# A change to a kernel

A Trainium2 kernel in raw Bass. Each change is traced through the code before it is run; then its result is given, and at the end why.

## The inputs

From the reference program:

~~~python
kernel_name = 'mk_pixart_resid_d2_seqx_r8_bb6ec2'
~~~

The reference program's inputs, by name, type and shape:

~~~text
x: float32 [32, 64, 128]
cond_1024: float32 [32, 128]
ctx_1024: float32 [32, 64, 128]
L0_xcond_W_attn: float32 [64, 256]
L0_xcond_b_attn: float32 [64]
L0_xcond_W_comb: float32 [128, 256]
L0_xcond_b_comb: float32 [128]
L0_xcond_W_ih: float32 [128, 128]
L0_xcond_b_ih: float32 [128]
L0_xcond_W_hh: float32 [128, 128]
L0_xcond_b_hh: float32 [128]
L0_xcond_W_out: float32 [128, 128]
L0_xcond_b_out: float32 [128]
L0_ffn_router_w: float32 [64, 128]
L0_ffn_e_bias: float32 [64]
L0_ffn_Wg: float32 [64, 128, 64]
L0_ffn_Wu: float32 [64, 128, 64]
L0_ffn_Wd: float32 [64, 64, 128]
L0_ffn_SWg: float32 [128, 128]
L0_ffn_SWu: float32 [128, 128]
L0_ffn_SWd: float32 [128, 128]
L1_xcond_attn1_wq: float32 [128, 1024]
L1_xcond_attn1_wk: float32 [128, 1024]
L1_xcond_attn1_wv: float32 [128, 1024]
L1_xcond_attn1_wo: float32 [1024, 128]
L1_xcond_attn1_bo: float32 [128]
L1_xcond_attn2_wq: float32 [128, 1024]
L1_xcond_attn2_wk: float32 [128, 1024]
L1_xcond_attn2_wv: float32 [128, 1024]
L1_xcond_attn2_wo: float32 [1024, 128]
L1_xcond_attn2_bo: float32 [128]
L1_xcond_ff_w1: float32 [128, 1024]
L1_xcond_ff_b1: float32 [1024]
L1_xcond_ff_w2: float32 [512, 128]
L1_xcond_ff_b2: float32 [128]
L1_xcond_norm1_w: float32 [128, 256]
L1_xcond_norm1_b: float32 [256]
L1_xcond_norm2_w: float32 [128, 256]
L1_xcond_norm2_b: float32 [256]
L1_xcond_norm3_w: float32 [128, 256]
L1_xcond_norm3_b: float32 [256]
L1_ffn_weight: float32 [128, 128]
L1_ffn_disha: float32 [64, 128]
~~~

## The kernel

This version passes the check below. Parts that the changes do not touch are left out, as marked.

~~~python
from contextlib import ExitStack
import concourse.bass as bass
from concourse import mybir
F32 = mybir.dt.float32
F16 = mybir.dt.float16
ALU = mybir.AluOpType
ACT = mybir.ActivationFunctionType
AX_X = mybir.AxisListType.X
P = 128
EPS = 1e-5
HALVES = ((0, 0), (0, 1), (1, 0))
SPLIT = 4097.0
WSCALE = 16.0
TAKEN = -3.0e38
IDLE_GAPS = 4
EXACT_OPS = 17
class Tally:
    def __init__(self, engine, sem, per):
        self.engine, self.sem, self.per = engine, sem, per
        self.base, self.n = 0, 0
    def resume(self, k):
        self.base = k * self.per
    def round(self, k):
        assert self.n in (0, self.per), (self.n, self.per)
        self.base, self.n = k * self.per, 0
    def end(self):
        assert self.n == self.per, (self.n, self.per)
    def mark(self, ins):
        ins.then_inc(self.sem, 1)
        self.n += 1
    def settle(self, ins):
        self.mark(ins)
        self.engine.wait_ge(self.sem, self.base + self.n)
def build(nc, ins, out):
    B, T, D = ins["x"].shape
    L = ins["ctx_1024"].shape[1]
    E, _, I = ins["L0_ffn_Wg"].shape
    TL = P // B
    NT = T // TL
    CH = 4
    TPC = NT // CH
    SPC = T // CH
    CT = SPC * B
    PAIRS = E // 2
    NPAIR = B // 2
    G = 8
    GE = E // G
    TOPG = 4
    DH = 64
    H = ins["L1_xcond_attn1_wq"].shape[1] // DH
    HP = H // 2
    FC = ins["L1_xcond_ff_w2"].shape[0] // P
    assert D == P and L == 64 and I == 64 and CT == 512 and H == 16 and TPC == 4
    ctx = ExitStack()
    with ctx:
        def sb(name, shape, dt=F32):
            return ctx.enter_context(nc.sbuf_tensor(name, shape, dt))
        def sem(name):
            return ctx.enter_context(nc.semaphore(name))
# ... lines 60 to 93 left out
        M = [sb(f"M{a}", [P, 2, H, P], F16) for a in range(2)]
        wv = sb("wv", [P, 2, 2, H * DH], F16)
        wo = [sb(f"wo{a}", [P, HP, P]) for a in range(2)]
        bo_row = [sb(f"bo_row{a}", [1, P]) for a in range(2)]
# ... lines 98 to 135 left out
        def xn2_half(m, x):
            return xn2_halves[:, bass.ds(m * 2 * CT + x * CT, CT)]
        stats = sb("stats", [P, TPC, 6])
        mv = sb("mv", [P, TPC, 2])
# ... lines 140 to 163 left out
        def feed(x, big, x3, xn, xnT, few, banks):
            t = {"th": big[:, 0:FC * CT].rearrange("p (c n) -> p c n", n=CT),
                 "hid": big[:, FC * CT:].rearrange("p (c n) -> p c n", n=CT), "x3": x3, "xn": xn, "xnT": xnT}
            t["stats"], t["mv"], t["rstd"] = (few[:, a:b] for a, b in ((0, 6 * TPC), (6 * TPC, 8 * TPC), (8 * TPC, 9 * TPC)))
            t["stats"] = t["stats"].rearrange("p (t n) -> p t n", n=6)
            t["mv"] = t["mv"].rearrange("p (t n) -> p t n", n=2)
            t["down_bank"], t["norm_bank"], t["last_bank"] = banks
            return t
        def tiles(v):
            return v.rearrange("p (t d) -> p t d", d=P)
        few = sfc[:, :, :].rearrange("p n e -> p (n e)")
        G_copy = ex[:, 2, :]
        feeds = {"A": feed("A", wd_f, x1c, xn2c[:, :, :], xn2T, few[:, 0:9 * TPC], (6, 0, 3)),
                 "B": feed("B", wu_f, tiles(wg_f[:, 0:CT]), tiles(wg_f[:, CT:2 * CT]), wg_f[:, 2 * CT:3 * CT],
                           few[:, 9 * TPC:18 * TPC], (7, 1, 4))}
        def up_banks(u):
            return u % 3, 3 + u % 3
        SLOTS = 4
        landing = thcb[:, :, :, :].rearrange("p a b n -> p (a b) n")
        halves_of = [[wg[:, 4 * c:4 * c + 4, x, :] for x in range(2)] for c in range(8)]
        halves_of.append([swgu[:, :, x, :] for x in range(2)])
        halves_of += [[wu[:, 4 * c:4 * c + 4, x, :] for x in range(2)] for c in range(8)]
        SHARED = 8
        WEIGHTS = len(halves_of)
        def landed(eng, c):
            eng.wait_ge(s[f"landed{c % SLOTS}"], 16 * (c // SLOTS + 1 + (c % SLOTS == SHARED % SLOTS and c >= SHARED)))
        def landing_view(c):
            return landing[:, c % SLOTS, 0:2 * P if c == SHARED else CT].rearrange("p (n d) -> p n d", d=P)
        def stream(x, gv, pp, po):
            g16 = gv[:, 0:2048].bitcast(F16).rearrange("p (x b h q) -> p x b h q", x=2, b=2, q=64)
            t = {"G": g16, "V": gv[:, 2048:4096].rearrange("p (b h d) -> p b h d", b=2, d=P),
                 "Pm": pp[:, 0:1024].rearrange("p (b h k) -> p b h k", b=2, k=64),
                 "Pn": pp[:, 1024:2048].rearrange("p (b h k) -> p b h k", b=2, k=64),
                 "PT": po[:, 0:1024].rearrange("p (b r d) -> p b r d", b=2, d=P),
                 "OT": po[:, 1024:2048].rearrange("p (h b q) -> p h b q", b=2, q=64)}
            few = thcb[:, 0 if x == "A" else 1, :, :].rearrange("p a b -> p (a b)")
            for n, name in enumerate(("x2s", "ctx32", "xin", "r1", "nrm", "h32", "h", "c")):
                t[name] = few[:, n * P:(n + 1) * P]
            for name in ("h", "c"):
                t[name] = t[name].bitcast(F16).rearrange("p (x d) -> p x d", x=2)
            for name, n in (("st", 6), ("mv", 2), ("rstd", 1)):
                t[name] = sb(f"{x}_{name}_sb", [P, n])
            for name in ("amax", "asum"):
                t[name] = sb(f"{x}_{name}_sb", [P, 2, HP])
            t["norm_bank"], t["W_bank"] = (6, 0) if x == "A" else (2, 1)
            t["G_banks"] = (2, 3, 6, 7) if x == "A" else (2, 3, 4, 5)
            t["pool_G"] = 2 if x == "A" else None
            t["dve_G"] = 3 if x == "A" else 4
            t["pool_P"] = (0, 1) if x == "A" else (0,)
            return t
        enc_f = encC[:, :, :, :].rearrange("p x j d -> p (x j d)").bitcast(F32)
        streams = {"A": stream("A", wg_f, wd_f[:, 0:2048], wd_f[:, 2048:4096]),
                   "B": stream("B", wu_f, xnT, enc_f)}
        ps = ctx.enter_context(nc.psum_tensor("ps", [P, 8, 512], F32))
        s = {n: sem(n) for n in (
            "ident_ready", "consts_ready", "waited_apart", "pick_ready", "x_in", "rnn_w_in", "ctx_in", "moe_w_in", "weights_hi", "weights_lo",
            *(f"landed{i}" for i in range(4)), "att_w_in", "qk_in", "norm_in", "out_stored",
            "setup_ps", "setup_dve", "setup_act", "split_hi", "dve_setup", "den0_ready", "xn_ready", "pool_chain", "exact_ready",
            "xnc_ready", "logits_ready", "nmax_ready", "exp_ready", "diag_ready", "eT_ready", "eb_hi", "eb_lo",
            "comb_ps_ready", "comb_ready", "hn_ready", "h_ready", "rnn_dve",
            "wout_ps", "flags_ready", "cnt_ready", "stats_ready", "rstd_ready", "norm_ready", "tr_ready",
            "x1T_ready", "xn2_next_ready", "xn2T_ready", "router_ps", "ez_ready", "coef_ready", "coefT_ps", "coefT_ready",
            "pro_dve", "gu_ps", "cb_ps", "th_ready", "cb_ready", "gu_ready", "hid_ready", "y_ready", "x2_ready",
            "unit_dve",
            "vbd_zero", "wv_in", "wv_split",
            *(f"{x}_{y}" for x in "AB" for y in (
                "slices", "ctx_split", "x2_ps", "stats", "rstd", "norm", "nT_ps", "h32", "h_hi", "h_lo", "G_ps", "G_hi", "G_lo",
                "V_ps", "V_sb", "S_ps", "sub", "exp", "rsum", "P_pool", "PT_ps", "PT_sb", "O_ps", "O_dve", "O_act",
                "W_ps", "done", "dve", "pool")),
            "A_G_copy", "A_G_pool", "B_P_dve",
            "f_up", "f_gelu", "f_hid", "f_dve", "f_pool", "f_out",
            *(f"f_{x}_{y}" for x in "AB" for y in ("stats", "rstd", "norm", "nT", "hT", "down", "nT2", "n2", "last")))}
        def apart(eng):
            eng.sem_inc(s["waited_apart"], 1)
        def bank(i):
            return ps[:, i, :]
        def step_banks(k):
            return (7, 6, 5, 4) if first(k) else (6, 6, 6, 6)
        def first(k):
            return isinstance(k, int) and k == 0
        COMB, ET, HN = (slice(2 * L + i * B, 2 * L + (i + 1) * B) for i in range(3))
        groups = []
        def tr(in_):
            return ("t", in_)
        groups.append(("rnn_w_in", [(0, tr(raw_attn[:, 0:D])), (L, tr(raw_attn[:, 0:D])),
                                    (2 * L, tr(raw_attn[:, D:])), (3 * L, tr(raw_attn[:, D:]))],
                       w_attnT[:, :, :].rearrange("p a b -> p (a b)"), None))
        groups.append(("rnn_w_in", [(0, tr(raw_comb[:, 0:D])), (P, tr(raw_comb[:, D:])), (2 * P, tr(raw_ih[:, :])),
                                    (3 * P, tr(raw_hh[:, :]))], w_T[:, :, :].rearrange("p a b -> p (a b)"), None))
        groups.append(("rnn_w_in", [(0, tr(raw_out[:, :])), (P, tr(raw_ffn[:, :])), (2 * P, tr(raw_cond[:, :])),
                                    (2 * P + B, tr(raw_router[:, :]))], w_T2[:, :], None))
        for g in range(4):
            groups.append(("ctx_in", [(i * P, tr(ctx_tok[:, 4 * g + i, :])) for i in range(4)],
                           ctxT[:, g * 512:(g + 1) * 512], None))
        for g in range(4):
            groups.append(("none", [(i * P, ("m", ctxT[:, (4 * g + i) * P:(4 * g + i + 1) * P], w_T[:, 1, :]))
                                    for i in range(4)],
                           tuple(encC[:, x, 4 * g:4 * g + 4, :] for x in range(2)), 3 + g))
        for g in range(4):
            groups.append(("xn_ready", [(i * P, tr(xn[:, 4 * g + i, :])) for i in range(4)],
                           xnT[:, g * 512:(g + 1) * 512], None))
        N_RNN = len(groups)
        for w in range(4):
# ... lines 267 to 270 left out
        for a in range(2):
            for g in range(4):
                heads = range(8 * (g // 2) + g % 2, 8 * (g // 2) + 8, 2)
                groups.append(("none", [((h % 8 // 2) * P, ("m", big[64 * (h % 2):64 * (h % 2) + 64, 2 * a, h // 2, :],
                                                       big[64 * (h % 2):64 * (h % 2) + 64, 2 * a + 1, h // 2, :]))
                                        for h in heads],
                               tuple(M[a][:, x, heads[0]:heads[0] + 7:2, :] for x in range(2)), N_RNN + 8 - 1))
        n_norm = len(groups)
        groups.append(("norm_in", [(j * B, ("m", norm_w[:, j // 2, (j % 2) * P:(j % 2 + 1) * P], condT))
                                   for j in range(6)], ss[:, :, :].rearrange("p a b -> p (a b)"), 2))
        N_SETUP = len(groups)
        def splits(g):
            return isinstance(groups[g][2], tuple)
        setup_sem = ["setup_dve" if splits(g) or g >= N_RNN and g % 2 else "setup_act" for g in range(N_SETUP)]
        setup_count = [setup_sem[:g + 1].count(setup_sem[g]) for g in range(N_SETUP)]
        split_count = [sum(splits(i) for i in range(g + 1)) for g in range(N_SETUP)]
        def evacuated(eng, g):
            eng.wait_ge(s[setup_sem[g]], setup_count[g])
        def all_evacuated(eng, g):
            for name in ("setup_dve", "setup_act"):
                if name in setup_sem[:g + 1]:
                    eng.wait_ge(s[name], setup_sem[:g + 1].count(name))
        def setup_bank(g):
            return bank(g % 8 if g < N_RNN else (g - N_RNN) % 4)
        LATE = {2 * i: N_RNN + i for i in range(N_SETUP - N_RNN)}
        LATE_OUT = {gap + (gap % 4 == 0): g for gap, g in LATE.items()}
        SPLITS = {**{4 * c + 3: c for c in range(SHARED + 1)}, **{56 + i: SHARED + 1 + i for i in range(8)}}
        def width(items):
            last, what = items[-1]
            n = what[1].shape[0] if what[0] == "t" else what[2].shape[-1]
            return last + n
        def evac_split(dve, g):
            hi, lo = groups[g][2]
            src = setup_bank(g).rearrange("p (a b) -> p a b", b=P)
            dve.wait_ge(s["setup_ps"], g + 1)
            nc.vector.tensor_copy(hi, src).then_inc(s["split_hi"], 1)
            dve.wait_ge(s["split_hi"], split_count[g])
            nc.vector.tensor_tensor(lo, src, hi, ALU.subtract).then_inc(s[setup_sem[g]], 1)
        def evac(eng, copy, g):
            dst = groups[g][2]
            eng.wait_ge(s["setup_ps"], g + 1)
            copy(dst, setup_bank(g)[:, 0:width(groups[g][1])]).then_inc(s[setup_sem[g]], 1)
        GAPS = IDLE_GAPS * SPC
        STOPS = {40: 0, 44: 1, 48: 2, 52: 3, 56: "sum", 57: "count", 58: "keep", 60: "scales"}
        PRO = {0: "project", 1: "residual", 2: "stats", 5: "norm", 6: "x1T", 7: "xn2T", 9: "router",
               **{gap: ("route", i) for i, gap in enumerate(g for g in range(10, 26) if g % IDLE_GAPS)}, 26: "coefT"}
        UNITS = PAIRS + 1
        U0 = 28
        unit_gap = [U0 + 2 * min(n, PAIRS - 1) for n in range(UNITS)]
        END_GAP = unit_gap[-1] + 6
        def units_at(gap, m, tail, delay=0):
            return [(chunk, n) for chunk, g in ((tail, gap + GAPS), (m, gap)) if chunk is not None
                    for n in range(UNITS) if unit_gap[n] + delay == g]
        def others(m, n):
            if isinstance(m, int) and m == 0 and n < 2:
                return None
            return m * UNITS + n - (1 if n else 0)
        def stages(eng, stage):
            stage(0, None, None, True)
            stage(1, 0, None, True)
            with eng.Fori(0, CH - 2) as j:
                stage(j + 2, j + 1, j, True)
            stage(CH, CH - 1, CH - 2, False)
            stage(CH + 1, None, CH - 1, False)
        def gaps_of(m, tail):
            return range(GAPS if m is not None or tail is None else END_GAP - GAPS + 1)
        ROUNDS = NPAIR // 2
        def turns(eng, score, output):
            def cycle(cur, prev):
                score("B", prev, norm=("A", cur), ended=("A", prev))
                score("A", cur, soft=("B", prev))
                output("B", prev, soft=("A", cur))
                output("A", cur, norm=("B", cur), ended=("B", prev))
            def body(i, before):
                cycle((i, 0), before)
                cycle((i, 1), (i, 0))
            body(0, None)
            with eng.Fori(0, ROUNDS - 1) as j:
                body(j + 1, (j, 1))
            cycle(None, (ROUNDS - 1, 1))
        def number(c):
            return 2 * c[0] + c[1]
        block = ctx.enter_context(nc.Block())
        @block.sync
        def _(sp):
            xv = ins["x"].rearrange("b (n t) d -> t b n d", t=TL)
            for tl in range(TL):
                sp.dma_start(xtok[tl * B:(tl + 1) * B, :, :], xv[tl]).then_inc(s["x_in"], 16)
            for a in range(2):
                sp.dma_start(ctx_tok[a * L:(a + 1) * L, :, :],
                             ins["ctx_1024"].rearrange("(j a) l d -> a l j d", a=2)[a]).then_inc(s["ctx_in"], 16)
            for a in range(2):
                for j, w in enumerate(("wq", "wk")):
                    sp.dma_start(raw_qk[:, 2 * a + j, :], ins[f"L1_xcond_attn{a + 1}_{w}"]).then_inc(s["qk_in"], 16)
            for a in range(2):
                sp.dma_start(wv32[:, a, :], ins[f"L1_xcond_attn{a + 1}_wv"]).then_inc(s["wv_in"], 16)
            sp.dma_start(swd[:, :], ins["L0_ffn_SWd"]).then_inc(s["moe_w_in"], 16)
            evacuated(sp, 6)
            for c in range(WEIGHTS):
                if c >= SLOTS:
                    sp.wait_ge(s["weights_lo"], c - SLOTS + 1)
                if c == SHARED + 1:
                    all_evacuated(sp, N_SETUP - 1)
                place, arrived = landing_view(c), s[f"landed{c % SLOTS}"]
                if c == SHARED:
                    for n, name in enumerate(("L0_ffn_SWg", "L0_ffn_SWu")):
                        sp.dma_start(place[:, n, :], ins[name]).then_inc(arrived, 16)
                else:
                    w, c0 = ("L0_ffn_Wg", c) if c < SHARED else ("L0_ffn_Wu", c - SHARED - 1)
                    sp.dma_start(landing[:, c % SLOTS, :].rearrange("p (e i) -> p e i", i=I),
                                 ins[w].rearrange("e h i -> h e i")[:, 8 * c0:8 * c0 + 8, :]).then_inc(arrived, 16)
            for a in range(2):
                sp.dma_start(wd[a * I:(a + 1) * I, :, :],
                             ins["L0_ffn_Wd"].rearrange("(n a) i h -> a i n h", a=2)[a]).then_inc(s["moe_w_in"], 16)
            for a in range(2):
                for half in range(2):
                    view = ins[f"L1_xcond_attn{a + 1}_wo"].rearrange("(r A s d) n -> A s d r n", A=2, s=2, d=DH)
                    for t in range(2):
                        sp.dma_start(wo[a][half * DH:(half + 1) * DH, t::2, :], view[half, t])\
                          .then_inc(s["att_w_in"], 16)
                sp.dma_start(bo_row[a][:, :], ins[f"L1_xcond_attn{a + 1}_bo"].unsqueeze(0)).then_inc(s["att_w_in"], 16)
# ... lines 392 to 401 left out
        ATT_DMAS = 2 * (4 + 1) + 4
        RNN_DMAS = 15
        MOE_DMAS = 3
        NORM_DMAS = 6
        @block.gpsimd
        def _(pool):
            chain = [0]
            def settle(ins_):
                chain[0] += 1
                ins_.then_inc(s["pool_chain"], 1)
                pool.wait_ge(s["pool_chain"], chain[0])
# ... lines 413 to 443 left out
            def pool_chunk(k, c):
                c0 = c * TPC
                def tok(t):
                    return t[:, bass.ds(c0, TPC), :]
                def col(v):
                    return v[:, bass.ds(c0, TPC)].unsqueeze(2).broadcast_to([P, TPC, P])
                qh, ql, p, w, t, u, e = (ex[:, i, :].rearrange("p (n d) -> p n d", d=P) for i in range(7))
                q = tok(xn)
# ... lines 452 to 480 left out
            def unit(m, n):
                done = m * UNITS + n
                pool.wait_ge(s["gu_ready"], done + 1)
                if n < PAIRS:
                    pool.wait_ge(s["cb_ready"], m * PAIRS + n + 1)
                if others(m, n) is not None:
                    pool.wait_ge(s["y_ready"], others(m, n))
                other = cbs[:, n % 2, :] if n < PAIRS else k_shared.broadcast_to([P, CT])
                nc.gpsimd.tensor_tensor(hid[:, n % 2, :], gu[:, n % 2, :], other, ALU.mult)\
                  .then_inc(s["hid_ready"], 1)
            def stage(k, m, tail, recur):
                for gap in gaps_of(m, tail):
                    if m is not None and PRO.get(gap) == "stats":
                        t = Tally(pool, s["rstd_ready"], 2)
                        t.round(m)
                        pool.wait_ge(s["stats_ready"], m + 1)
                        t.settle(nc.gpsimd.tensor_tensor(rstd[:, :], mv[:, :, 1], k_eps.broadcast_to([P, TPC]), ALU.add))
                        t.mark(nc.gpsimd.tensor_tensor(rstd[:, :], rstd[:, :], k_rsqrt.broadcast_to([P, TPC]), ALU.pow))
                    for chunk, n in units_at(gap, m, tail, 1):
                        unit(chunk, n)
            stages(pool, stage)
            pool.wait_ge(s["gu_ps"], CH * UNITS)
            nc.gpsimd.memset(streams["A"]["V"], 0.0).then_inc(s["vbd_zero"], 1)
            pool.wait_ge(s["vbd_zero"], 2)
            def norm_part(x, c):
                if c is None:
                    return
                t, (i, a) = streams[x], c
                tally = tallies[x]
                if a == 0:
                    tally.round(i)
                for n in ((0, 1) if a == 0 else (2,)):
                    pool.wait_ge(s[f"{x}_stats"], 3 * i + n + 1)
                    tally.settle(nc.gpsimd.tensor_tensor(t["rstd"][:, :], t["mv"][:, 1:2], k_eps, ALU.add))
                    nc.gpsimd.tensor_tensor(t["rstd"][:, :], t["rstd"][:, :], k_rsqrt, ALU.pow)\
                      .then_inc(s[f"{x}_rstd"], 1)
                if a == 0:
                    pool.wait_ge(s[f"{x}_slices"], 2 * i + 2)
                    nc.gpsimd.tensor_tensor(t["c"][:, 1, :], t["ctx32"][:, :], t["c"][:, 0, :], ALU.subtract)\
                      .then_inc(s[f"{x}_ctx_split"], 1)
            def soft_part(x, c):
                if c is None:
                    return
                t, q = streams[x], number(c)
                for b in t["pool_P"]:
                    pool.wait_ge(s[f"{x}_rsum"], 2 * q + b + 1)
                    nc.gpsimd.tensor_tensor(t["Pn"][:, b], t["Pm"][:, b],
                                            t["asum"][:, b, :].unsqueeze(2).broadcast_to([P, HP, 64]), ALU.mult)\
                      .then_inc(s[f"{x}_P_pool"], 1)
            def g_low(x, c):
                if c is not None and streams[x]["pool_G"] is not None:
                    t, g = streams[x], streams[x]["pool_G"]
                    pool.wait_ge(s[f"{x}_G_copy"], number(c) + 1)
                    lo, hi = (t["G"][:, n, :, 4 * g:4 * g + 4, :].rearrange("p b h q -> p h b q") for n in (1, 0))
                    nc.gpsimd.tensor_tensor(lo, G_copy.rearrange("p (h b q) -> p h b q", h=4, b=2), hi, ALU.subtract)\
                      .then_inc(s[f"{x}_G_pool"], 1)
            def score(x, c, norm=None, soft=None, ended=None):
                g_low(x, c)
                output(x, c, norm, soft, ended)
            def output(x, c, norm=None, soft=None, ended=None):
                if norm:
                    norm_part(*norm)
                if soft:
                    soft_part(*soft)
# ... lines 545 to 557 left out
        def _(act):
# ... lines 559 to 573 left out
            for n in range(3):
                act.dma_start(norm_b[:, 2 * n:2 * n + 2],
                              ins[f"L1_xcond_norm{n + 1}_b"].rearrange("(c p) -> p c", p=P),
                              allow_slow_non_contiguous=True).then_inc(s["norm_in"], 16)
            copy = nc.scalar.copy
            def setup(g):
                evac(act, copy, g)
            for g in range(N_RNN):
                if setup_sem[g] == "setup_act":
                    setup(g)
            def rnn_exp(k, st):
                t = k * SPC + st
                act.wait_ge(s["nmax_ready"], t + 1)
                nc.scalar.activation(e_sb[:, :], bank(step_banks(k)[0])[0:B, 0:2 * L], ACT.Exp, bias=nmax[:, :],
                                     accum_out=esum[:, :]).then_inc(s["exp_ready"], 1)
            def rnn_tanh(k, st):
                t = k * SPC + st
                act.wait_ge(s["hn_ready"], t + 1)
                nc.scalar.activation(Hc[:, st, :], bank(step_banks(k)[3])[:, HN], ACT.Tanh, bias=bh[:, :])\
                  .then_inc(s["h_ready"], 1)
            def xn_chunk(k):
                if not first(k):
                    act.wait_ge(s["hn_ready"], k * SPC)
                nc.scalar.copy(xnc[:, :], xnT[:, bass.ds(k * CT, CT)]).then_inc(s["xnc_ready"], 1)
            def part(m, p):
                if p == "x1T":
                    act.wait_ge(s["tr_ready"], 2 * m + 1)
                    act.wait_ge(s["wv_split"], 1)
                    nc.scalar.copy(xT[:, :, bass.ds(m * SPC, SPC)].rearrange("p b t -> p t b"),
                                   bank(7).rearrange("p (t b) -> p t b", b=B)).then_inc(s["x1T_ready"], 1)
                elif p == "router":
                    act.wait_ge(s["router_ps"], m + 1)
                    nc.scalar.activation(ez[:, :, :], bank(7)[:, 0:TPC * E].rearrange("p (n e) -> p n e", e=E),
                                         ACT.Exp, scale=-1.0).then_inc(s["ez_ready"], 1)
            def unit(m, n):
                if n == 0:
                    act.wait_ge(s["coefT_ps"], m + 1)
                    if not first(m):
                        act.wait_ge(s["cb_ps"], m * PAIRS)
                    nc.scalar.copy(coefT[:, :], bank(7)[:, 0:256].bitcast(F16)).then_inc(s["coefT_ready"], 1)
                done = m * UNITS + n
                act.wait_ge(s["gu_ps"], done + 1)
# ... lines 616 to 646 left out
            evacuated(act, 2)
            nc.scalar.copy(Hc[:, SPC - 1, :], condT).then_inc(s["h_ready"], 1)
            all_evacuated(act, N_RNN - 1)
            stages(act, stage)
            act.wait_ge(s["x2_ready"], CH)
            act.wait_ge(s["vbd_zero"], 2)
            xT_f = xT[:, :, :].rearrange("p b t -> p (b t)")
            def slices(x, c):
                if c is not None and c[1] == 0:
                    t, pair = streams[x], c[0] * 2 + (x == "B")
                    nc.scalar.copy(t["x2s"][:, :], xT_f[:, bass.ts(pair, P)]).then_inc(s[f"{x}_slices"], 1)
                    nc.scalar.copy(t["ctx32"][:, :], ctxT[:, bass.ts(pair, P)])
                    nc.scalar.copy(t["c"][:, 0, :], ctxT[:, bass.ts(pair, P)]).then_inc(s[f"{x}_slices"], 1)
            def exps(x, c, b):
                if c is not None:
                    t = streams[x]
                    act.wait_ge(s[f"{x}_sub"], 2 * number(c) + b + 1)
                    nc.scalar.activation(t["Pm"][:, b], t["Pm"][:, b], ACT.Exp, scale=1.0 / DH ** 0.5)\
                      .then_inc(s[f"{x}_exp"], 1)
            def score(x, c, norm=None, soft=None, ended=None):
                t = streams[x]
                if norm:
                    slices(*norm)
                for g in range(4):
                    if c is not None:
                        act.wait_ge(s[f"{x}_G_ps"], 4 * number(c) + g + 1)
                        nc.scalar.copy(t["G"][:, 0, :, 4 * g:4 * g + 4, :].rearrange("p b h q -> p h b q"),
                                       bank(t["G_banks"][g]).rearrange("p (h b q) -> p h b q", h=4, b=2)).then_inc(s[f"{x}_G_hi"], 1)
                        if g == t["pool_G"]:
                            nc.scalar.copy(G_copy, bank(t["G_banks"][g])).then_inc(s[f"{x}_G_copy"], 1)
                    if soft and g in (1, 3):
                        exps(*soft, g // 2)
                if c is not None:
                    act.wait_ge(s[f"{x}_V_ps"], number(c) + 1)
                    for b in range(2):
                        for A in range(2):
                            src = ps[64 * b:64 * b + 64, 2:4, :].rearrange("p k (r a x) -> p (k r) a x", a=2, x=2 * DH)
                            nc.scalar.copy(
                                t["V"][64 * A:64 * A + 64, b, :, 64 * A:64 * A + 64].rearrange("p (r t) x -> p r t x", t=2),
                                src[:, :, A, :].rearrange("p r (t x) -> p r t x", t=2)).then_inc(s[f"{x}_V_sb"], 1)
            def output(x, c, norm=None, soft=None, ended=None):
                t = streams[x]
                if norm:
                    slices(*norm)
                if c is not None:
                    for b in range(2):
                        act.wait_ge(s[f"{x}_PT_ps"], 2 * number(c) + b + 1)
                        nc.scalar.copy(t["PT"][:, b], bank(6 + b).rearrange("p (r x) -> p r x", x=P))\
                          .then_inc(s[f"{x}_PT_sb"], 1)
                if soft:
                    exps(*soft, 0)
                    exps(*soft, 1)
                if c is not None:
                    act.wait_ge(s[f"{x}_O_ps"], 2 * number(c) + 2)
                    nc.scalar.copy(t["OT"][:, HP // 2:, :, :].rearrange("p h b q -> p (h b q)"), bank(7)).then_inc(s[f"{x}_O_act"], 1)
            turns(act, score, output)
            with act.Fori(0, CH // 2) as j:
                for u in range(2 * FC):
                    x, c = "AB"[u // FC], u % FC
                    act.wait_ge(s["f_up"], (j * 2 * FC + u) * 2 + 2)
                    nc.scalar.activation(feeds[x]["th"][:, c, :], bank(up_banks(u)[1]), ACT.Gelu,
                                         bias=b1c[:, FC + c:FC + c + 1]).then_inc(s["f_gelu"], 1)
                for x in "AB":
                    act.wait_ge(s[f"f_{x}_nT2"], j + 1)
                    nc.scalar.copy(feeds[x]["xnT"], bank(feeds[x]["norm_bank"])).then_inc(s[f"f_{x}_n2"], 1)
        @block.vector
        def _(dve):
            V = nc.vector
            chain = [0]
            def settle(ins_):
                chain[0] += 1
                ins_.then_inc(s["dve_setup"], 1)
                dve.wait_ge(s["dve_setup"], chain[0])
# ... lines 720 to 747 left out
            def split(hi, lo, a, t, u):
                settle(V.tensor_scalar(t, a, SPLIT, None, mul))
                settle(V.tensor_tensor(u, t, a, sub))
                settle(V.tensor_tensor(hi, t, u, sub))
                settle(V.tensor_tensor(lo, a, hi, sub))
# ... lines 753 to 771 left out
            def setup(g):
                if splits(g):
                    evac_split(dve, g)
                else:
                    evac(dve, V.tensor_copy, g)
# ... lines 777 to 921 left out
            def unit(m, n):
                done = m * UNITS + n
                dve.wait_ge(s["th_ready"], done + 1)
                if others(m, n) is not None or n == 1:
                    dve.wait_ge(s["gu_ready"], done)
                V.scalar_tensor_tensor(ga[:, :], th[:, n % 2, :], 1.0, bank(n % 2), add, mul)\
                 .then_inc(s["unit_dve"], 1)
                dve.wait_ge(s["unit_dve"], done + 1)
                if others(m, n) is not None:
                    dve.wait_ge(s["hid_ready"], others(m, n))
                V.tensor_tensor(gu[:, n % 2, :], ga[:, :], bank(2 + n % 2), mul).then_inc(s["gu_ready"], 1)
            def add_units(m):
                dve.wait_ge(s["y_ready"], (m + 1) * UNITS)
                dst = xT[:, :, bass.ds(m * SPC, SPC)].rearrange("p b t -> p t b")
                dve.wait_ge(s["x1T_ready"], m + 1)
                V.tensor_tensor(dst, dst, bank(5).rearrange("p (t b) -> p t b", b=B), add)\
                 .then_inc(s["x2_ready"], 1)
            def stage(k, m, tail, recur):
# ... lines 940 to 943 left out
                for gap in gaps_of(m, tail):
# ... lines 945 to 958 left out
                    if tail is not None and gap + GAPS == END_GAP:
                        if m is None:
                            dve.wait_ge(s["gu_ps"], CH * UNITS)
                            V.memset(streams["B"]["V"], 0.0).then_inc(s["vbd_zero"], 1)
                        add_units(tail)
                    for chunk, n in units_at(gap, m, tail, 1):
# ... lines 965 to 968 left out
            def pair_stats(x, v):
                t = streams[x]
                tallies[x].settle(V.bn_stats(t["st"][:, :], v))
                apart(dve)
                V.bn_aggr(t["mv"][:, :], t["st"][:, :]).then_inc(s[f"{x}_stats"], 1)
            def normed(x, c, n, dst, v):
                t = streams[x]
                dve.wait_ge(s[f"{x}_rstd"], 3 * c[0] + n + 1)
                return V.tensor_scalar(dst, v, t["mv"][:, 0:1], t["rstd"][:, :], sub, mul)
            def finish(x, c):
                if c is None:
                    return
                t, (i, a) = streams[x], c
                dve.wait_ge(s[f"{x}_W_ps"], number(c) + 1)
                w = bank(t["W_bank"])[:, 0:P]
                if a == 0:
# ... lines 985 to 990 left out
            def norm_part(x, c, step):
                if c is None:
                    return
                t, (i, a) = streams[x], c
                q, pair = number(c), i * 2 + (x == "B")
                low = bank(t["norm_bank"])
                if step == 0:
                    if a == 0:
                        tallies[x].round(i)
                        dve.wait_ge(s[f"{x}_x2_ps"], i + 1)
                        tallies[x].settle(V.tensor_copy(x2tok[:, bass.ds(pair, 1), :].rearrange("p n d -> p (n d)"),
                                                        low[:, P:2 * P]))
                        pair_stats(x, low[:, P:2 * P])
                    else:
                        pair_stats(x, t["r1"][:, :])
                elif step == 1:
                    if a == 0:
                        tallies[x].settle(normed(x, c, 0, t["xin"][:, :], low[:, P:2 * P]))
                        pair_stats(x, t["xin"][:, :])
                elif step == 2:
                    normed(x, c, a + 1, t["nrm"][:, :], (t["r1"] if a else t["xin"])[:, :]).then_inc(s[f"{x}_norm"], 1)
                else:
                    dve.wait_ge(s[f"{x}_nT_ps"], q + 1)
                    for b in range(2):
                        V.tensor_scalar(t["h32"][:, b * 64:(b + 1) * 64], low[:, b * 64:(b + 1) * 64],
                                        ss[:, 2 * a, bass.ds(pair * 2 + b, 1)], ss[:, 2 * a + 1, bass.ds(pair * 2 + b, 1)],
                                        mul, add).then_inc(s[f"{x}_h32"], 1)
                    dve.wait_ge(s[f"{x}_h32"], 2 * q + 2)
                    V.tensor_copy(t["h"][:, 0, :], t["h32"][:, :]).then_inc(s[f"{x}_h_hi"], 1)
                    dve.wait_ge(s[f"{x}_h_hi"], q + 1)
                    V.tensor_tensor(t["h"][:, 1, :], t["h32"][:, :], t["h"][:, 0, :], sub).then_inc(s[f"{x}_h_lo"], 1)
            def soft_max(x, c, b):
                if c is not None:
                    t = streams[x]
                    tallies[x].resume(c[0])
                    dve.wait_ge(s[f"{x}_S_ps"], 2 * number(c) + b + 1)
                    S = bank(4 + b).rearrange("p (h k) -> p h k", k=64)
                    tallies[x].settle(V.tensor_reduce(t["amax"][:, b, :], S, AX_X, ALU.max))
                    V.tensor_tensor(t["Pm"][:, b], S, t["amax"][:, b, :].unsqueeze(2).broadcast_to([P, HP, 64]), sub)\
                     .then_inc(s[f"{x}_sub"], 1)
            def soft_sum(x, c, b):
                if c is not None:
                    t = streams[x]
                    dve.wait_ge(s[f"{x}_exp"], 2 * number(c) + b + 1)
                    tallies[x].settle(V.tensor_reduce(t["asum"][:, b, :], t["Pm"][:, b], AX_X, add))
                    V.reciprocal(t["asum"][:, b, :], t["asum"][:, b, :]).then_inc(s[f"{x}_rsum"], 1)
                    if b not in t["pool_P"]:
                        dve.wait_ge(s[f"{x}_rsum"], 2 * number(c) + b + 1)
                        V.tensor_tensor(t["Pn"][:, b], t["Pm"][:, b],
                                        t["asum"][:, b, :].unsqueeze(2).broadcast_to([P, HP, 64]), mul)\
                         .then_inc(s[f"{x}_P_dve"], 1)
            def g_low(x, c, g):
                if c is not None and g != streams[x]["pool_G"]:
                    t = streams[x]
                    dve.wait_ge(s[f"{x}_G_hi"], 4 * number(c) + g + 1)
                    lo, hi = (t["G"][:, n, :, 4 * g:4 * g + 4, :].rearrange("p b h q -> p h b q") for n in (1, 0))
                    V.tensor_tensor(lo, bank(t["G_banks"][g]).rearrange("p (h b q) -> p h b q", h=4, b=2), hi, sub)\
                     .then_inc(s[f"{x}_G_lo"], 1)
            def score(x, c, norm=None, soft=None, ended=None):
                if soft:
                    soft_max(*soft, 0)
                    g_low(x, c, 0)
                    g_low(x, c, 1)
                    soft_max(*soft, 1)
                    g_low(x, c, 2)
                    g_low(x, c, 3)
                    soft_sum(*soft, 0)
                    soft_sum(*soft, 1)
                else:
                    finish(*ended)
                    norm_part(*norm, 0)
                    g_low(x, c, 0)
                    g_low(x, c, 1)
                    norm_part(*norm, 1)
                    g_low(x, c, 2)
                    g_low(x, c, 3)
                    norm_part(*norm, 2)
                    norm_part(*norm, 3)
            def output(x, c, norm=None, soft=None, ended=None):
                if soft:
                    soft_max(*soft, 0)
                    soft_max(*soft, 1)
                else:
                    finish(*ended)
                    norm_part(*norm, 0)
                    norm_part(*norm, 1)
                if c is not None:
                    t = streams[x]
                    dve.wait_ge(s[f"{x}_O_ps"], 2 * number(c) + 1)
                    V.tensor_copy(t["OT"][:, 0:HP // 2, :, :].rearrange("p h b q -> p (h b q)"), bank(6)).then_inc(s[f"{x}_O_dve"], 1)
                if soft:
                    soft_sum(*soft, 0)
                    soft_sum(*soft, 1)
                else:
                    norm_part(*norm, 2)
                    norm_part(*norm, 3)
            turns(dve, score, output)
            for x in "AB":
                dve.wait_ge(s[f"{x}_done"], ROUNDS)
            ft = Tally(dve, s["f_dve"], 2 * (2 * (TPC + TPC - 1) + 3))
            with dve.Fori(0, CH // 2) as j:
                ft.round(j)
                def feed_stats(x, v):
                    t = feeds[x]
                    for i in range(TPC):
                        ft.mark(V.bn_stats(t["stats"][:, i, :], v(i)))
                    dve.wait_ge(s["f_dve"], ft.base + ft.n)
                    apart(dve)
                    for i in range(TPC):
                        last = V.bn_aggr(t["mv"][:, i, :], t["stats"][:, i, :])
                        if i < TPC - 1:
                            ft.mark(last)
                    last.then_inc(s[f"f_{x}_stats"], 1)
                def feed_norm(x, n, v):
                    t = feeds[x]
                    dve.wait_ge(s[f"f_{x}_rstd"], j * 2 + n + 1)
                    for i in range(TPC):
                        V.tensor_scalar(t["xn"][:, i, :], v(i), t["mv"][:, i, 0:1], t["rstd"][:, i:i + 1], sub, mul)\
                         .then_inc(s[f"f_{x}_norm"], 1)
                def chunk(x):
                    return j * 2 + "AB".index(x)
                def a2(x):
                    return lambda i: a2tok[:, bass.ds(chunk(x) * TPC + i, 1), :].rearrange("p n d -> p (n d)")
                for x in "AB":
                    feed_stats(x, a2(x))
# ... lines 1116 to 1146 left out
        def _(pe):
# ... lines 1148 to 1180 left out
                def logits_of_x(st):
                    mm(logits, xnc[:, st * B:(st + 1) * B], w_attnT[:, 0, :], start=True, stop=False)
                    mm(logits, ones_row[0:1, 0:B], battn_row[:, :], start=False, stop=False)
# ... lines 1184 to 1265 left out
                    mm(bank(4), pick[:, n, :], coefT[:, :],
                       start=True, stop=True).then_inc(s["cb_ps"], 1)
            def down(m, n):
                if n == 0 and not first(m):
                    pe.wait_ge(s["x2_ready"], m)
                pe.wait_ge(s["hid_ready"], m * UNITS + n + 1)
                mm(bank(5), wd[:, n, :] if n < PAIRS else swd[:, :], hid[:, n % 2, :],
                   start=(n == 0), stop=(n == UNITS - 1)).then_inc(s["y_ready"], 1)
            def stage(k, m, tail, recur):
                for gap in gaps_of(m, tail):
                    st, place = divmod(gap, IDLE_GAPS)
                    if recur:
                        rnn(k, st, place)
                    if first(k) and gap in LATE:
                        setup(LATE[gap])
                    if first(k) and STOPS.get(gap) == "count":
                        pe.wait_ge(s["flags_ready"], 1)
                        mm(bank(3)[:, 0:NT], upto[:, :], flags[:, :], start=True, stop=False)
                        mm(bank(3)[:, 0:NT], same[:, :], excl[:, :], start=False, stop=True).then_inc(s["cnt_ready"], 1)
                    if m is not None and gap in PRO:
                        part(m, PRO[gap])
                    for chunk, n in units_at(gap, m, tail, 5):
                        down(chunk, n)
                    for chunk, n in units_at(gap, m, tail):
                        unit(chunk, n)
            stages(pe, stage)
            pe.wait_ge(s["att_w_in"], 16 * ATT_DMAS)
            pe.wait_ge(s["wv_split"], 1)
            def x2_transpose(x, c):
                if c is not None and c[1] == 0:
                    t = streams[x]
                    pe.wait_ge(s[f"{x}_slices"], 2 * c[0] + 1)
                    if x == "B":
                        pe.wait_ge(s["A_V_sb"], 4 * number(c) + 4)
                    nc.tensor.transpose(bank(t["norm_bank"])[:, P:2 * P], t["x2s"][:, :], ident[:, :])\
                      .then_inc(s[f"{x}_x2_ps"], 1)
            def norm_transpose(x, c):
                if c is not None:
                    t = streams[x]
                    pe.wait_ge(s[f"{x}_norm"], number(c) + 1)
                    nc.tensor.transpose(bank(t["norm_bank"])[:, 0:P], t["nrm"][:, :], ident[:, :])\
                      .then_inc(s[f"{x}_nT_ps"], 1)
            def score(x, c, norm=None, soft=None, ended=None):
                if norm:
                    x2_transpose(*norm)
                if c is not None:
                    t, q, a = streams[x], number(c), c[1]
                    src = t["h"] if a == 0 else t["c"]
                    o, before = ("A", (c[0], a)) if x == "B" else ("B", soft[1])
                    if before is not None:
                        pe.wait_ge(s[f"{o}_V_sb"], 4 * number(before) + 4)
                    pe.wait_ge(s[f"{x}_h_lo"], q + 1)
                    for g in range(4):
                        if g >= 2 and before is not None and x == "B":
                            pe.wait_ge(s[f"{o}_sub"], 2 * number(before) + g - 1)
                        for h in range(4):
                            for n, (u, v) in enumerate(HALVES):
                                m = mm(bank(t["G_banks"][g])[:, h * P:(h + 1) * P], M[a][:, u, 4 * g + h, :], t["h"][:, v, :],
                                       start=(n == 0), stop=(n == 2))
                        m.then_inc(s[f"{x}_G_ps"], 1)
                    if a == 1:
                        pe.wait_ge(s[f"{x}_ctx_split"], c[0] + 1)
                    pe.wait_ge(s[f"{x}_G_lo"], t["dve_G"] * q + 2)
                    for v in range(2):
                        for n, (u, w) in enumerate(HALVES):
                            m = mm(bank(2 + v), src[:, u, :], wv[:, a, w, v * 512:(v + 1) * 512],
                                   start=(n == 0), stop=(n == 2))
                    m.then_inc(s[f"{x}_V_ps"], 1)
                if norm:
                    norm_transpose(*norm)
                if c is not None:
                    pe.wait_ge(s[f"{x}_G_lo"], t["dve_G"] * (q + 1))
                    if t["pool_G"] is not None:
                        pe.wait_ge(s[f"{x}_G_pool"], q + 1)
                    for b in range(2):
                        if x == "A" and before is not None:
                            pe.wait_ge(s["B_sub"], 2 * number(before) + b + 1)
                        for h in range(HP):
                            for n, (u, v) in enumerate(HALVES):
                                m = mm(bank(4 + b)[:, h * 64:(h + 1) * 64],
                                       t["G"][:, u, b, 2 * h:2 * h + 2, :].rearrange("p h q -> p (h q)"),
                                       src[:, v, b * 64:(b + 1) * 64], start=(n == 0), stop=(n == 2))
                        m.then_inc(s[f"{x}_S_ps"], 1)
            def output(x, c, norm=None, soft=None, ended=None):
                if norm:
                    x2_transpose(*norm)
                if c is not None:
                    t, q, a = streams[x], number(c), c[1]
                    for b in range(2):
                        if b in t["pool_P"]:
                            pe.wait_ge(s[f"{x}_P_pool"], len(t["pool_P"]) * q + b + 1)
                        else:
                            pe.wait_ge(s[f"{x}_P_dve"], q + 1)
                        for k in range(HP // 2):
                            m = nc.tensor.transpose(bank(6 + b)[:, k * P:(k + 1) * P],
                                                    t["Pn"][:, b, 2 * k:2 * k + 2, :].rearrange("p h k -> p (h k)"),
                                                    ident[:, :])
                        m.then_inc(s[f"{x}_PT_ps"], 1)
                    w = bank(t["W_bank"])[:, 0:P]
                    mm(w, ones_row[:, :], bo_row[a][:, :], start=True, stop=False)
                    pe.wait_ge(s[f"{x}_V_sb"], 4 * q + 4)
                    for part in range(2):
                        for b in range(2):
                            if part == 0:
                                pe.wait_ge(s[f"{x}_PT_sb"], 2 * q + b + 1)
                            for i in range(HP // 2):
                                h = part * HP // 2 + i
                                m = mm(bank(6 + part)[:, i * P + b * 64:i * P + b * 64 + 64], t["V"][:, b, h, :],
                                       t["PT"][:, b, h // 2, (h % 2) * 64:(h % 2 + 1) * 64], start=True, stop=True)
                        m.then_inc(s[f"{x}_O_ps"], 1)
                if norm:
                    norm_transpose(*norm)
                if c is not None:
                    for h in range(HP):
                        if h == 0:
                            pe.wait_ge(s[f"{x}_O_dve"], q + 1)
                        elif h == HP // 2:
                            pe.wait_ge(s[f"{x}_O_act"], q + 1)
                        m = mm(w, t["OT"][:, h, :, :].rearrange("p b q -> p (b q)"), wo[a][:, h, :],
                               start=False, stop=(h == HP - 1))
                    m.then_inc(s[f"{x}_W_ps"], 1)
            turns(pe, score, output)
            with pe.Fori(0, CH // 2) as j:
                for x in "AB":
                    t = feeds[x]
                    pe.wait_ge(s[f"f_{x}_norm"], j * 2 * TPC + TPC)
                    for i in range(TPC):
                        last = nc.tensor.transpose(bank(t["down_bank"])[:, i * P:(i + 1) * P], t["xn"][:, i, :], ident[:, :])
                    last.then_inc(s[f"f_{x}_nT"], 1)
                for u in range(2 * FC):
                    x, c = "AB"[u // FC], u % FC
                    if c == 0:
                        pe.wait_ge(s[f"f_{x}_hT"], j + 1)
                    if u >= 3:
# ... lines 1400 to 1423 left out
_OUT = (32, 64, 128)
def kernel(**inputs):
# ... lines 1426 to 1430 left out
    for name, value in inputs.items():
        a = np.ascontiguousarray(value)
        arrays[f"in_{name}"] = a
        aps[name] = nc.dram_tensor(f"in_{name}", a.shape, mybir.dt.from_np(a.dtype), kind="ExternalInput").ap()
    out = nc.dram_tensor("out_x", _OUT, F32, kind="ExternalOutput").ap()
    build(nc, aps, out)
    r = run_bass_kernel_spmd(nc, [arrays], core_ids=[0])
    return r.results[0]["out_x"]
~~~

## The check

Each version is built for the chip and then run in the instruction-level simulator with its race detector on. The run must end, and the outputs must be finite and agree with the reference within bounds. A version can fail by a data race, a semaphore race, a deadlock, NaN or inf, wrong values, a read of memory that it has not written, or a refusal by the build. The simulator fills memory that was never written with NaN and refuses most reads of bytes that still belong to an earlier tile.

## Change 1, to the kernel above

~~~diff
--- before.py
+++ after.py
@@ -209,6 +209,7 @@
             t["G_banks"] = (2, 3, 6, 7) if x == "A" else (2, 3, 4, 5)
             t["pool_G"] = 2 if x == "A" else None
             t["dve_G"] = 3 if x == "A" else 4
+            t["act_V"] = [(b, A) for b in range(2) for A in range(2)][:4 if x == "A" else 3]
             t["pool_P"] = (0, 1) if x == "A" else (0,)
             return t
         enc_f = encC[:, :, :, :].rearrange("p x j d -> p (x j d)").bitcast(F32)
@@ -230,7 +231,7 @@
                 "slices", "ctx_split", "x2_ps", "stats", "rstd", "norm", "nT_ps", "h32", "h_hi", "h_lo", "G_ps", "G_hi", "G_lo",
                 "V_ps", "V_sb", "S_ps", "sub", "exp", "rsum", "P_pool", "PT_ps", "PT_sb", "O_ps", "O_dve", "O_act",
                 "W_ps", "done", "dve", "pool")),
-            "A_G_copy", "A_G_pool", "B_P_dve",
+            "A_G_copy", "A_G_pool", "B_P_dve", "B_V_dve",
             "f_up", "f_gelu", "f_hid", "f_dve", "f_pool", "f_out",
             *(f"f_{x}_{y}" for x in "AB" for y in ("stats", "rstd", "norm", "nT", "hT", "down", "nT2", "n2", "last")))}
         def apart(eng):
@@ -348,6 +349,14 @@
             with eng.Fori(0, ROUNDS - 1) as j:
                 body(j + 1, (j, 1))
             cycle(None, (ROUNDS - 1, 1))
+        def v_blocks(x, b, A):
+            src = ps[64 * b:64 * b + 64, 2:4, :].rearrange("p k (r a x) -> p (k r) a x", a=2, x=2 * DH)
+            return (streams[x]["V"][64 * A:64 * A + 64, b, :, 64 * A:64 * A + 64].rearrange("p (r t) x -> p r t x", t=2),
+                    src[:, :, A, :].rearrange("p r (t x) -> p r t x", t=2))
+        def v_copied(eng, x, n):
+            eng.wait_ge(s[f"{x}_V_sb"], len(streams[x]["act_V"]) * n)
+            if x == "B":
+                eng.wait_ge(s["B_V_dve"], n)
         def number(c):
             return 2 * c[0] + c[1]
         block = ctx.enter_context(nc.Block())
@@ -678,12 +687,8 @@
                         exps(*soft, g // 2)
                 if c is not None:
                     act.wait_ge(s[f"{x}_V_ps"], number(c) + 1)
-                    for b in range(2):
-                        for A in range(2):
-                            src = ps[64 * b:64 * b + 64, 2:4, :].rearrange("p k (r a x) -> p (k r) a x", a=2, x=2 * DH)
-                            nc.scalar.copy(
-                                t["V"][64 * A:64 * A + 64, b, :, 64 * A:64 * A + 64].rearrange("p (r t) x -> p r t x", t=2),
-                                src[:, :, A, :].rearrange("p r (t x) -> p r t x", t=2)).then_inc(s[f"{x}_V_sb"], 1)
+                    for quarter in t["act_V"]:
+                        nc.scalar.copy(*v_blocks(x, *quarter)).then_inc(s[f"{x}_V_sb"], 1)
             def output(x, c, norm=None, soft=None, ended=None):
                 t = streams[x]
                 if norm:
@@ -1065,6 +1070,9 @@
                     g_low(x, c, 2)
                     g_low(x, c, 3)
                     norm_part(*norm, 2)
+                    if c is not None:
+                        dve.wait_ge(s["B_V_ps"], number(c) + 1)
+                        V.tensor_copy(*v_blocks("B", 1, 1)).then_inc(s["B_V_dve"], 1)
                     norm_part(*norm, 3)
             def output(x, c, norm=None, soft=None, ended=None):
                 if soft:
@@ -1296,7 +1304,7 @@
                     t = streams[x]
                     pe.wait_ge(s[f"{x}_slices"], 2 * c[0] + 1)
                     if x == "B":
-                        pe.wait_ge(s["A_V_sb"], 4 * number(c) + 4)
+                        v_copied(pe, "A", number(c) + 1)
                     nc.tensor.transpose(bank(t["norm_bank"])[:, P:2 * P], t["x2s"][:, :], ident[:, :])\
                       .then_inc(s[f"{x}_x2_ps"], 1)
             def norm_transpose(x, c):
@@ -1313,7 +1321,7 @@
                     src = t["h"] if a == 0 else t["c"]
                     o, before = ("A", (c[0], a)) if x == "B" else ("B", soft[1])
                     if before is not None:
-                        pe.wait_ge(s[f"{o}_V_sb"], 4 * number(before) + 4)
+                        v_copied(pe, o, number(before) + 1)
                     pe.wait_ge(s[f"{x}_h_lo"], q + 1)
                     for g in range(4):
                         if g >= 2 and before is not None and x == "B":
@@ -1363,7 +1371,7 @@
                         m.then_inc(s[f"{x}_PT_ps"], 1)
                     w = bank(t["W_bank"])[:, 0:P]
                     mm(w, ones_row[:, :], bo_row[a][:, :], start=True, stop=False)
-                    pe.wait_ge(s[f"{x}_V_sb"], 4 * q + 4)
+                    v_copied(pe, x, q + 1)
                     for part in range(2):
                         for b in range(2):
                             if part == 0:
~~~

### Trace

1. The hunks in order.
 - `act_V`: the list of (b, A) quarters, 4 for A, 3 for B, namely (0,0), (0,1), (1,0).
 - New semaphore `B_V_dve`.
 - New helpers `v_blocks` (views of PSUM banks 2 and 3 and of `V`) and `v_copied` (waits on `V_sb` and, for B, on `B_V_dve`).
 - ScalarE's copy loop runs over `act_V`.
 - VectorE's `score` else-branch gains a wait on `B_V_ps` and a copy of quarter (1,1), between `norm_part(*norm, 2)` and `norm_part(*norm, 3)`.
 - TensorE: three `V_sb` waits become `v_copied`, in `x2_transpose`, in `score` before the G matmuls, and in `output` before the O matmuls.

2. Are the views unchanged? The source is `ps[64*b:64*b+64, 2:4, :]`, split as k r a x with x=128, a=2, giving (k r)=4. After `src[:, :, A, :]` and the split into t=2 and x the shape is [64, 4, 2, 64]. The destination `V[64*A:64*A+64, b, :, 64*A:64*A+64]` has 8 heads as r=4, t=2, x=64. These expressions equal the removed ones. For (1,1) the source and destination both start at partition 64; both are F32, with a PSUM source and an SBUF destination. The Trainium skill's PSUM page lets VectorE read PSUM, so the operand is legal.

3. Does VectorE's else-branch only ever serve B? `cycle` calls `score("B", prev, norm=("A", cur), ...)` and `score("A", cur, soft=...)`. The second takes the `soft` branch, so the literal "B" is right. On the first cycle prev is None and `if c is not None` skips both the wait and the copy. The last cycle has prev=(ROUNDS-1,1) and copies once; cur=None only empties the norm parts.

4. Counts. For B with c=(0,0): ScalarE raises `B_V_sb` to 3 and VectorE raises `B_V_dve` to 1; `v_copied(pe, "B", 1)` waits for 3 and 1. For (0,1): 6 and 2. In the loop with j=0, c=(1,0): number 2, waits 9 and 3. At the end, number 2·ROUNDS−1 gives 6·ROUNDS and 2·ROUNDS. A keeps 4 per turn, so `v_copied(pe, "A", number(c)+1)` equals the former value. Each semaphore has one incrementing engine. The named semaphores printed come to about 154. Counts close.

5. Can the added VectorE wait close a cycle? In TensorE's `score("B", prev)` the order is A's x2 transpose, the G matmuls, the wait for `B_G_lo` at 4q+2, the V matmuls, then `norm_transpose(A)`, the wait for `B_G_lo` at 4(q+1), then S. VectorE has issued `g_low` 0 to 3 and A's norm step 2 before the new wait, so `B_G_lo` and `A_norm` do not depend on it. For a=1, V also needs `B_ctx_split`, raised by GpSimd in its earlier `norm_part` for B. V can therefore run, and step 3's `A_nT_ps` follows. No deadlock.

6. Can `V` be overwritten while the previous O matmuls still read it? `B_V_ps` rises on a matmul issued after those O matmuls, and the Trainium skill's tensor-engine page says matmuls complete in program order. VectorE's wait thus covers that reuse. The initial zeroing of B's `V` is covered too: ScalarE waits for `vbd_zero` at 2 before its slices, and `B_V_ps` descends from those slices. The off-diagonal halves stay zero as before.

7. Can banks 2 and 3 be overwritten before the new copy reads them? After B's V, the next writer is `score("A", cur, soft=("B", prev))`. Its `v_copied(pe, "B", number(prev)+1)` precedes the G matmuls and includes `B_V_dve`. Bank 2 as B's norm bank is used later, in `output("A")`. For the last prev, `output("B")` waits before O, and the feed follows. Write-after-read closes at that line.

8. Are the two readers ordered against each other? ScalarE: `act.wait_ge(s[f"{x}_V_ps"], number(c) + 1)` and then the copies (0,0), (0,1), (1,0). VectorE: `dve.wait_ge(s["B_V_ps"], number(c) + 1)` and then (1,1). ScalarE's third copy has b=1, so it reads partitions 64–127 of banks 2 and 3. VectorE's copy also has b=1, so it reads partitions 64–127 of banks 2 and 3. Only the columns differ (A=0 against A=1), within the same two banks and quadrants 2 and 3. Both waits are met by the same V matmul. Nothing makes VectorE wait for `B_V_sb` or ScalarE wait for `B_V_dve`.

9. Does that matter for two reads? The Trainium skill's PSUM page says a ScalarE read with a VectorE read on one bank × quadrant raises a collision, disjoint columns included, and returns wrong data. Quarters (0,0) and (0,1) lie on partitions 0–63 and are harmless beside (1,1). If both engines start at once, VectorE's 512-element copy may finish while ScalarE is still on b=0. But VectorE first has to finish `g_low` 2 and 3 and A's norm step 2, which waits on GpSimd's rstd, so it can arrive while (1,0) runs. Timing does not order the pair.

10. Do the other printed PSUM reads share this pattern? O is split by bank, VectorE on 6 and ScalarE on 7. `g_low` reads a G bank only after `G_hi`. The printed ScalarE/VectorE pairs there are separated by bank or by a semaphore; only the new one is not. The omitted bodies (`finish`, `rnn`, `route`) are not judged.

11. Weighing. Views, counts, reuse and liveness all hold, so values should be right if the reads do not interfere. The one open fault is the unordered pair of reads of banks 2 and 3, partitions 64–127, met at B's first V. It fails if the check treats read against read as a bank conflict; if it counts only pairs with a write, the version passes. The forecast is a PSUM bank conflict, with real doubt.

Verdict before the run: it fails with a data race (chance of passing: 42 in 100).

### Result

The version failed with a data race.

~~~text
PsumBankConflict: PSUM bank conflict (core 0): Activation READ(ps) and the earlier DVE READ(ps) both use PSUM bank 2, partitions 64-95, and nothing orders them: the earlier instruction is DVE instruction #1224 and engine Activation is only synchronized with DVE instructions through #1220.
Prior Instruction I-4745 : DVE TensorCopy wait:S[B_V_ps]>=1 out=[dt.float32@wu_set+265280:[[4096, 64], [128, 8], [1, 64]]] in=[dt.float32@ps_set+263296:[[4096, 64], [256, 4], [1, 128]]]  update:S[B_V_dve]++1
Current Instruction I-2254 : ACT TensorCopy out=[dt.float32@wu_set+3072:[[4096, 64], [128, 8], [1, 64]]] in=[dt.float32@ps_set+263168:[[4096, 64], [256, 4], [1, 128]]]  update:S[B_V_sb]++1
~~~

## Trying a fix

Steps 8 and 9 found this fault. The Activation copy I-2254 is quarter (1,0); the earlier DVE copy I-4745, which waits for `B_V_ps` at 1, is (1,1). Both read bank 2, partitions 64-95. This repair orders that pair; copying (1,0) first lets VectorE's wait name it alone.

~~~diff
--- before.py
+++ after.py
@@ -210,5 +210,5 @@
             t["pool_G"] = 2 if x == "A" else None
             t["dve_G"] = 3 if x == "A" else 4
-            t["act_V"] = [(b, A) for b in range(2) for A in range(2)][:4 if x == "A" else 3]
+            t["act_V"] = [(1, 0), (0, 0), (0, 1), (1, 1)][:4 if x == "A" else 3]
             t["pool_P"] = (0, 1) if x == "A" else (0,)
             return t
@@ -1073,4 +1073,5 @@
                     if c is not None:
                         dve.wait_ge(s["B_V_ps"], number(c) + 1)
+                        dve.wait_ge(s["B_V_sb"], len(streams["B"]["act_V"]) * number(c) + 1)
                         V.tensor_copy(*v_blocks("B", 1, 1)).then_inc(s["B_V_dve"], 1)
                     norm_part(*norm, 3)
~~~

The first `B_V_sb` increment of each turn now belongs to (1,0), so VectorE reads partitions 64-127 after ScalarE has. ScalarE's other two copies read partitions 0-63. Its later increments follow the counted one in ScalarE's order, and its copies need nothing from `norm_part(*norm, 3)`, so no cycle arises. The later bank writers still wait for `B_V_dve`. The remaining risk is a separate fault hidden behind this stop, likely small. Chance of passing: 90 in 100.

The patched version passed the check.

The run confirms that the order of (1,0) before (1,1) clears the message and brings no new failure; the patched version was not run on a chip. The patch cures the fault and keeps the split. It gives up the overlap of those two quarters, while (0,0) and (0,1) may still run beside (1,1). The kept `B_V_ps` wait is now implied by the `B_V_sb` wait. Neither hunk was tested alone.

## Why change 1 failed

The deciding rule comes from the message and agrees with the Trainium skill's PSUM page: ScalarE and VectorE may not read one bank × quadrant at once, disjoint columns included. Before the change, all four reads stood in ScalarE's one queue.

A chip would be exposed too: the skill measured this read pairing raising an error and returning wrong data when overlapping. Whether these two copies overlap on a chip is not run.

The trace in hindsight. The forecast was right, by the real cause. Step 8 decided it. The recounts agree: 154 semaphores; B's waits 3 and 1, 6 and 2, 9 and 3, ending at 6·ROUNDS and 2·ROUNDS; 512 elements per partition in the copy. Step 11's doubt, whether read against read counts, is settled by the message, at the first V as forecast. The doubt could have been smaller, since the page cited in step 9 already includes such reads. The patched version keeps the views, counts and liveness argued in steps 2 to 7. Step 10 left `finish`, `rnn` and `route` unjudged as omitted.

To carry over. When part of a PSUM evacuation moves from ScalarE to VectorE, list each copy's bank and 32-partition quadrant, and require a completion wait between any two engines' accesses that share one, even if both only read disjoint columns.
